# A change to a kernel

A Trainium2 kernel in raw Bass. Each change is traced through the code before it is run; then its result is given, and at the end why.

## The inputs

From the reference program:

~~~python
kernel_name = 'mk_xattn_ffn_d1_seqx_r4_6f6e0c'
~~~

The reference program's inputs, by name, type and shape:

~~~text
x: float32 [8, 512, 512]
ctx_512: float32 [8, 1601, 128]
L0_xattn_Wq: float32 [512, 512]
L0_xattn_Wkv_expand: float32 [1024, 128]
L0_xattn_Wout: float32 [512, 512]
L0_ffn_router_w: float32 [4096, 512]
L0_ffn_router_b: float32 [4096]
L0_ffn_expert_w: float32 [8, 512, 512]
L0_ffn_expert_b: float32 [8, 512]
~~~

## The kernel

This version passes the check below. Parts that the changes do not touch are left out, as marked.

~~~python
from contextlib import ExitStack
import concourse.bass as bass
from concourse import mybir
ALU = mybir.AluOpType
ACT = mybir.ActivationFunctionType
F32 = mybir.dt.float32
F32R = mybir.dt.float32r
BF16 = mybir.dt.bfloat16
AX_X = mybir.AxisListType.X
P = 128
B, S, H = 8, 512, 512
NH, HD = 16, 32
KC = H // P
QB = S // P
HC = P // HD
NE, O = 8, 512
# ... lines 17 to 22 left out
STACK = 3 * HD
SHIFT_ROWS = 2
# ... lines 25 to 28 left out
def build(nc, x, ctxT, wqT, wkvT, woT, routerT, router_b, expertT, expert_b, out):
    ctx = ExitStack()
    with ctx:
# ... lines 32 to 52 left out
        moments = keep("moments", [P, QB, 2], F32)
        rstd = keep("rstd", [P, QB], F32)
# ... lines 55 to 57 left out
        half = keep("half", [P, 1], F32)
        minus_half = keep("minus_half", [P, 1], F32)
        eps = keep("eps", [P, 1], F32)
# ... lines 61 to 63 left out
        wq_h = att("wq_h", [P, KC, H], F32R)
        wq_l = att("wq_l", [P, KC, H], F32R)
        wkv_h = att("wkv_h", [P, 2 * H], F32R)
        wkv_l = att("wkv_l", [P, 2 * H], F32R)
        xt = att("xt", [P, QB, H], F32)
        xnT_h = att("xnT_h", [P, KC, S], F32R)
        xnT_l = att("xnT_l", [P, KC, S], F32R)
        ctx_raw = att("ctx_raw", [P, S], F32)
        ctx_h = att("ctx_h", [P, S], F32R)
        ctx_l = att("ctx_l", [P, S], F32R)
        early = (att.at - keep.at) // (4 * KC * O)
        v_sb = att("v_sb", [P, QB, H], F32)
        qk = att("qk", [P, 4, S], F32R)
        QH, QL, KH, KL = range(4)
        qk_st = [att(f"qk_st{i}", [P, 2, HC, S], F32R) for i in range(KC)]
        pT_at = att.at
        pT = [att(f"pT{kb}", [P, HC, S - kb * P], F32) for kb in range(QB)]
# ... lines 81 to 86 left out
        future = att("future", [P, S], F32)
        ident_r = att("ident_r", [P, P], F32R, at=c_all_at)
        mask_r = att("mask_r", [P, P], F32R, at=c_all_at + 4 * P)
        acc = att("acc", [P, HC, S - P], F32)
        o_sb = [att(f"o_sb{i}", [P, S], F32) for i in range(3)]
        prep_at = att.at
        oT_h = att("oT_h", [P, KC, S], F32R)
        oT_l = att("oT_l", [P, KC, S], F32R)
        wo_h = att("wo_h", [P, KC, H], F32R)
        wo_l = att("wo_l", [P, KC, H], F32R)
        xr_at = att.at
        xr = att("xr", [P, 2, H], F32)
        qk_second = att("qk_second", [P, 4, S], F32R, at=prep_at + 4 * KC * S)
# ... lines 100 to 106 left out
        wq_raw = raw("wq_raw", [P, KC, H], F32)
        wkv_raw = raw("wkv_raw", [P, 2 * H], F32)
        wo_raw = raw("wo_raw", [P, KC, H], F32)
# ... lines 110 to 115 left out
        xb = [ffn(f"xb{i}", [P, H], F32) for i in range(2)]
        hT = [ffn(f"hT{i}", [P, 2, KC, P], F32R) for i in range(2)]
        slot = 4 * KC * O
        EARLY = 3
# ... lines 120 to 150 left out
        x1 = nc.dram_tensor("x1", [NT * P, H], F32, kind="Internal").ap()
        lg_all = nc.dram_tensor("lg_all", [NT * P, ND * O], F32, kind="Internal").ap()
        w_fix = nc.dram_tensor("w_fix", [NE, H, O], F32, kind="Internal").ap()
# ... lines 154 to 156 left out
        hT_all = nc.dram_tensor("hT_all", [NT * P, 2 * H], F32, kind="Internal").ap()
# ... lines 158 to 163 left out
        d_ps = ps[1]
        r_ps = d_ps[0:HC * QB, 0:P]
        last_o_ps, last_d_ps = j_ps
        first_x_ps = (j_ps[0], j_ps[1], o_ps, d_ps)
        first_k_ps, first_q_ps = e_ps[:, 0, :], e_ps[:, 1, :]
        l_ps = [pairs[i // 2][:, i % 2, :] for i in range(4)]
# ... lines 170 to 176 stand in the diff
            hT_mm hT_hi hT_lo lg_mm lg_ok lg_first0 lg_first1 lg_first2 lg_out_a lg_out_b lg_out_c lg_out_d lg_in0 lg_in1 top gap_ok th_ok second_ok u_ok w2_ok count first_step c_sum c_half c_ok
            ew_hi ew_lo hT_out0 hT_out1 xe_in0 xe_in1 hT_in0 hT_in1
            y_mm acc y_out
        """.split()
        names += [f"raw{e}_in" for e in range(NE)]
        names += [f"fix{k}_in" for k in range(ND)]
# ... lines 183 to 214 left out
        def f32(ap):
            return ap.bitcast(F32)
        def three(pe, dst, lh, ll, rh, rl, start, stop):
            pe.matmul(dst, lh, rh, start=start, stop=False)
            pe.matmul(dst, lh, rl, start=False, stop=False)
            return pe.matmul(dst, ll, rh, start=False, stop=stop)
# ... lines 221 to 270 left out
        NORMED = {"ln": "xn_ok", "ln2": "hn_ok"}
# ... lines 272 to 282 left out
        def spread(rows):
            return rows.rearrange("k o -> () k o").broadcast_to([P, rows.shape[0], O])
        def heads_of(n):
            return qk_second if isinstance(n, int) and n == 1 else qk
        def stack_head(queue, n, c, hh):
            done = f"first{hh // 2}" if isinstance(n, int) and n == 0 else f"stacked{hh // 2}"
            for g, (q, k) in enumerate(((QH, KH), (QL, KH), (QH, KL))):
                queue.dma_start(f32(qk_st[c][g * HD:(g + 1) * HD, :, hh]),
                                f32(heads_of(n)[hh * HD:(hh + 1) * HD, q:k + 1:k - q])).then_inc(s[done], 16)
        def wait_stacked(eng, n, pair):
            if isinstance(n, int) and n == 0:
# ... lines 294 to 306 stand in the diff
                sp.wait_ge(s["nm_lo"], n + 1)
                for k, part in enumerate((nm_h, nm_l)):
                    row = slice(STACK + k, STACK + k + 1)
                    sp.dma_start(f32(qk_st[c][row, 0].rearrange("p h (i q) -> p (h i) q", q=P)),
                                 f32(part[0:HC * QB, :])).then_inc(s["rows_in"], 16)
            def stack(n, c, heads=range(HC)):
                sp.wait_ge(s["k_hi"], n + 1)
                sp.wait_ge(s["k_lo"], n + 1)
                sp.wait_ge(s["q_hi"], n + 1)
                sp.wait_ge(s["q_lo"], n + 1)
                for hh in heads:
                    stack_head(sp, n, c, hh)
            def tokens(ap, b):
                return ap[b * S:(b + 1) * S, :].rearrange("(i p) h -> p i h", p=P)
            def load_x(b):
                sp.wait_ge(s["xT_mm"], b * QB)
                sp.dma_start(xt[:], tokens(x, b)).then_inc(s["x_in"], 16)
            def block(ap, b, i):
                return ap[b * S + i * P:b * S + (i + 1) * P, :]
# ... lines 326 to 333 left out
            def body(b, first, more, further):
                for c in range(KC):
# ... lines 336 to 340 left out
                    if c == 0 and more:
                        sp.wait_ge(s["ctx_split"], (b + 1) * 2)
                        sp.dma_start(ctx_raw[:], ctxT[(b + 1) * P:(b + 2) * P, :]).then_inc(s["ctx_in"], 16)
                    if not first:
# ... lines 345 to 347 left out
                        elif c == 1:
                            store_sum(b - 1, 0)
                            load_residual(b - 1, 2)
                        elif c == 2:
# ... lines 352 to 362 left out
                    if first and c == 1:
                        sp.wait_ge(s["prep_ok"], 3)
                        sp.dma_start(rows_less, neg_row[0:ND, :]).then_inc(s["prep_out"], 16)
                        for a in range(KC):
                            cols = slice(a * O, (a + 1) * O)
                            sp.dma_start(rows_neg[:, cols], neg_expert[0:NE, :]).then_inc(s["prep_out"], 16)
                        sp.dma_start(rows_bias, bias_row[0:ND, :]).then_inc(s["prep_out"], 16)
            def load_corrections(c):
                sp.wait_ge(s["shifted"], (NB - KC + c) * UNITS)
                rows, base, ks, done = ((rows_e, base_e, slice(0, EARLY), s["base_in"]) if c == 2 else
                                        (rows_l, base_l, slice(EARLY, ND), s["late_in"]))
                if c == 2:
                    sp.dma_start(base[:], RAW_BASE).then_inc(done, 16)
                sp.dma_start(rows[:, :, 1, :], spread(rows_less[ks, :])).then_inc(done, 16)
                sp.dma_start(rows[0:1, :, 0, :], rows_bias[ks, :].rearrange("k o -> () k o")).then_inc(done, 16)
                if c == 3:
                    sp.wait_ge(s["summed"], NB - 1)
                    sp.dma_start(base[:], RAW_BASE).then_inc(done, 16)
# ... lines 381 to 409 left out
            sp.dma_start(neg_row[0:ND, :], routerT[0, 0:1, :].broadcast_to([ND, O])).then_inc(s["prep_in"], 16)
            sp.dma_start(bias_row[0:ND, :], router_b[1:NE, :]).then_inc(s["prep_in"], 16)
            sp.dma_start(bias_base[0:ND, :], router_b[0:1, :].broadcast_to([ND, O])).then_inc(s["prep_in"], 16)
# ... lines 413 to 426 left out
            def store_logits(t, part, k, tile, a, b):
                sp.wait_ge(s["lg_ok"], t * ND + k)
                sp.dma_start(logits_of(t, a, b), tile).then_inc(s[f"lg_out_{part}"], 16)
# ... lines 430 to 497 left out
        def _(pe):
            def freed(task, k):
                for name in {"Q": ("q_hi", "q_lo"), "K": ("k_hi", "k_lo"), "V": ("v_ok",),
                             "LNT": ("xT_hi", "xT_lo"), "WO": ("x1_ok",)}[task]:
                    pe.wait_ge(s[name], k + 1)
            def norm_turn(g, i, bank):
                pe.wait_ge(s["xn_ok"], g + 1)
                for k in range(KC):
                    mm = pe.transpose(bank[:, k * P:(k + 1) * P], xt[:, i, k * P:(k + 1) * P], ident[:])
                mm.then_inc(s["xT_mm"], 1)
            def queries(n, c, k, bank=j_ps[1]):
                if c == 0 and k == 0:
                    pe.wait_ge(s["xT_hi"], n + QB)
                    pe.wait_ge(s["xT_lo"], n + QB)
                cols = slice(c * P, (c + 1) * P)
                mm = three(pe, bank[:], wq_h[:, k, cols], wq_l[:, k, cols], xnT_h[:, k, :], xnT_l[:, k, :],
                           k == 0, k == KC - 1)
                if k == KC - 1:
                    mm.then_inc(s["q_mm"], 1)
            def keys(c, b, bank):
                if c == 0:
                    pe.wait_ge(s["ctx_split"], (b + 1) * 2)
                cols = slice(c * P, (c + 1) * P)
                three(pe, bank[:], wkv_h[:, cols], wkv_l[:, cols], ctx_h[:], ctx_l[:], True, True)\
                    .then_inc(s["k_mm"], 1)
            def values(kb, bank=j_ps[0]):
                rows = slice(kb * P, (kb + 1) * P)
                three(pe, bank[:], ctx_h[:, rows], ctx_l[:, rows], wkv_h[:, H:2 * H], wkv_l[:, H:2 * H],
                      True, True)\
                    .then_inc(s["v_mm"], 1)
            def project_out(b, i, c, bank):
                rows = slice(i * P, (i + 1) * P)
                mm = three(pe, j_ps[bank][:], oT_h[:, c, rows], oT_l[:, c, rows], wo_h[:, c, :], wo_l[:, c, :],
                           c == 0, c == KC - 1)
                if c == KC - 1:
                    mm.then_inc(s["wo_mm"], 1)
            def scores(n, c, v, heads=(0, 1), mask=False):
# ... lines 535 to 539 left out
                for j in heads:
# ... lines 541 to 543 left out
                    mm = pe.matmul(s_ps[:, j, 0:w], qk_st[c][0:STACK, 0, hh, i * P:w], qk_st[c][0:STACK, 1, hh, 0:w],
                                   start=True, stop=not mask)
                    if not mask:
                        mm.then_inc(s["scores"], 1)
# ... lines 548 to 556 left out
            def shifted_scores(n, c, v, final=False):
                u = n * UNITS + v
                dst = s_ps if final and v % 2 else e_ps
                kb, pair = v // 2, v % 2
                w = S - kb * P
# ... lines 562 to 566 left out
                elif some(u):
                    pe.wait_ge(s["exps"], u)
                for j in range(2):
                    hh = 2 * pair + j
                    mm = pe.matmul(dst[:, j, 0:w], qk_st[c][0:STACK + SHIFT_ROWS, 1, hh, kb * P:(kb + 1) * P],
                                   qk_st[c][0:STACK + SHIFT_ROWS, 0, hh, kb * P:S], start=True, stop=not final)
                if final:
                    for j in range(2):
                        mm = pe.matmul(dst[:, j, 0:P], mask_r[:], ident_r[:], start=False, stop=True)
                mm.then_inc(s["shifted"], 1)
            def values_of(n, c, b, kb):
# ... lines 578 to 582 left out
                for hh in range(HC):
                    h = c * HC + hh
                    mm = pe.matmul(o_ps[hh * HD:(hh + 1) * HD, kb * P:S], v_sb[:, kb, h * HD:(h + 1) * HD],
                                   pT[kb][:, hh, :], start=(kb == 0), stop=(kb == QB - 1),
                                   tile_position=(0, hh * HD), skip_group_check=True)
                if kb > 0:
                    mm.then_inc(s["pv"], 1)
            def first_sums(n, turned):
# ... lines 591 to 593 left out
                for hh in range(HC):
                    mm = pe.matmul(d_ps[hh * HD:(hh + 1) * HD, 0:P], ones[:], pT[0][:, hh, 0:P],
                                   start=True, stop=True, tile_position=(0, hh * HD), skip_group_check=True)
                mm.then_inc(s["pv"], 1)
            def other_sums(n):
                pe.wait_ge(s["added"], (n + 1) * ADDS)
                for hh in range(HC):
                    mm = pe.matmul(d_ps[hh * HD:(hh + 1) * HD, P:S], ones[:], acc[:, hh, :],
                                   start=True, stop=True, tile_position=(0, hh * HD), skip_group_check=True)
                mm.then_inc(s["summed"], 1)
            def last_group(kb):
                n, c, b = NB - 1, KC - 1, B - 1
                pe.wait_ge(s["exps"], n * UNITS + 2 * kb + 2)
                if kb == 0:
                    pe.wait_ge(s["x1_ok"], b * QB)
                    freed("Q", n)
                for hh in range(HC):
                    h = c * HC + hh
                    pe.matmul(last_o_ps[hh * HD:(hh + 1) * HD, kb * P:S], v_sb[:, kb, h * HD:(h + 1) * HD],
                              pT[kb][:, hh, :], start=(kb == 0), stop=(kb == QB - 1),
                              tile_position=(0, hh * HD), skip_group_check=True)
                for hh in range(HC):
                    mm = pe.matmul(last_d_ps[hh * HD:(hh + 1) * HD, kb * P:S], ones[:], pT[kb][:, hh, :],
                                   start=(kb == 0), stop=(kb == QB - 1), tile_position=(0, hh * HD),
                                   skip_group_check=True)
                mm.then_inc(s["summed" if kb == QB - 1 else "pv"], 1)
# ... lines 620 to 623 left out
            def first_scores(v):
                i, pair = block_of(v), v % 2
                dst = e_ps if pair else s_ps
# ... lines 627 to 631 left out
                for j in range(2):
                    hh = 2 * pair + j
                    pe.matmul(dst[:, j, 0:w], qk_st[0][0:STACK, 0, hh, i * P:w], qk_st[0][0:STACK, 1, hh, 0:w],
                              start=True, stop=False)
                for j in range(2):
                    pe.matmul(dst[:, j, i * P:w], ident_r[:], mask_r[:], start=False, stop=True)\
                        .then_inc(s["scores"], 1)
# ... lines 639 to 663 stand in the diff
            freed("Q", 0)
            pe.wait_ge(s["const_r"], 2)
            for v in range(UNITS):
                first_scores(v)
                if v in (1, 2):
                    queries(2, 2, v + 1)
                if v == 4:
                    pe.wait_ge(s["v_ok"], 1)
                    values(2, o_ps)
            pe.wait_ge(s["v_ok"], 2)
            turn_maxima(0, 0)
            pe.wait_ge(s["v_ok"], 3)
            values(3, o_ps)
# ... lines 677 to 683 stand in the diff
                last = not more
                held = [("K", b * KC + AHEAD - 1), ("Q", b * KC + AHEAD - 1)]
                def take(bank, task, k):
                    freed(*held[bank])
                    held[bank] = (task, k)
                for c in range(KC):
# ... lines 690 to 699 left out
                    def turn_tokens(i):
                        take(1 - i % 2, "LNT", (b + 1) * QB + i)
                        norm_turn((b + 1) * QB + i, i, j_ps[1 - i % 2])
                    for v in range(UNITS):
# ... lines 704 to 712 left out
                        if v in QUERY and ahead:
                            if QUERY[v] == 0:
                                take(1, "Q", n + AHEAD)
                            queries(n + AHEAD, (c + AHEAD) % KC, QUERY[v])
# ... lines 717 to 749 left out
            def project_last(i, c):
                rows = slice(i * P, (i + 1) * P)
# ... lines 752 to 754 left out
                mm = three(pe, l_ps[i], oT_h[:, c, rows], oT_l[:, c, rows], wo_h[:, c, :], wo_l[:, c, :],
                           c == 0, c == KC - 1)
                if c == KC - 1:
                    mm.then_inc(s["wo_mm"], 1)
            def turn_block(t, i):
# ... lines 760 to 765 left out
                for k in range(KC):
                    mm = pe.transpose(h_ps[:, k * P:(k + 1) * P], xb[i][:, k * P:(k + 1) * P], ident[:])
                mm.then_inc(s["hT_mm"], 1)
            over_batches(pe, body, epilogue)
            def first_three():
                for n, (k, i) in enumerate(FIRST_ORDER):
# ... lines 772 to 779 left out
                    elif n < 2 + QB:
# ... lines 781 to 783 left out
                    for c in range(KC):
                        if n == 0 and c == KC // 2:
                            turn_block(1, 1)
                        mm = three(pe, first_bank(n), hT_h[i][:, c], hT_l[i][:, c], w_h[:, k, c, :],
                                   w_l[:, k, c, :], c == 0, c == KC - 1)
                    mm.then_inc(s["lg_mm"], 1)
# ... lines 790 to 793 left out
            def route(t, i, more):
                pe.wait_ge(s["hT_hi"], t + 1)
                pe.wait_ge(s["hT_lo"], t + 1)
                for k in range(ND):
# ... lines 798 to 800 left out
                    for c in range(KC):
                        mm = three(pe, bank, hT_h[i][:, c], hT_l[i][:, c], w_h[:, k, c, :], w_l[:, k, c, :],
                                   c == 0, c == KC - 1)
                    mm.then_inc(s["lg_mm"], 1)
# ... lines 805 to 814 left out
            def experts(t, i, pair, loading):
                pe.wait_ge(s[f"hT_in{i}"], (pair + 1) * 16)
                for e in range(NE):
# ... lines 818 to 824 left out
                    for k in range(KC):
                        mm = three(pe, l_ps[e % 4], hT_h[i][:, k], hT_l[i][:, k], w_h[:, e, k, :],
                                   w_l[:, e, k, :], k == 0, k == KC - 1)
                    mm.then_inc(s["y_mm"], 1)
# ... lines 829 to 836 left out
        def _(act):
            def load_router(k):
                if k == 0:
                    act.wait_ge(s["q_mm"], NB)
                    act.wait_ge(s["k_mm"], NB)
                    act.wait_ge(s["v_mm"], B * QB)
                act.dma_start(w_raw[:, k], raw_router(k)).then_inc(s[f"fix{k}_in"], 16)
            def hi_router(k):
                if k == 0:
                    for pair in range(2):
# ... lines 847 to 855 stand in the diff
                    .then_inc(s["xT_hi"], 1)
            def hi_of(n, part, name, bank):
                act.wait_ge(s[name + "_mm"], n + 1)
                if not isinstance(n, int) or n >= 2:
                    if isinstance(n, int) and n == 2:
                        wait_stacked(act, 0, 0)
                        wait_stacked(act, 0, 1)
                    wait_stacked(act, n - 1, 0)
                    wait_stacked(act, n - 1, 1)
                act.activation(heads_of(n)[:, part], bank[:], ACT.Copy, scale=SCALE if name == "q" else 1.0)\
                    .then_inc(s[name + "_hi"], 1)
            def hi_shift(n):
# ... lines 868 to 870 left out
                act.activation(nm_h[0:HC * QB, :], r_ps, ACT.Copy).then_inc(s["nm_hi"], 1)
            def hi_outputs(n, c, b):
# ... lines 873 to 875 left out
                act.activation(oT_h[:, c, :], o_sb[OUT_BUF[c]][:], ACT.Copy).then_inc(s["o_hi"], 1)
# ... lines 877 to 886 left out
            def norm_tokens(g, i):
                act.wait_ge(s["ln_nb"], g + 1 - QB)
                act.activation(xt[:, i, :], xt[:, i, :], ACT.Identity, scale=rstd[:, i:i + 1], bias=nmean[:, i:i + 1])\
                    .then_inc(s["xn_ok"], 1)
            act.preload_act_table_set("natural_log_exp_and_others")
            def stack(n, heads):
                act.wait_ge(s["k_hi"], n + 1)
                act.wait_ge(s["k_lo"], n + 1)
                act.wait_ge(s["q_hi"], n + 1)
                act.wait_ge(s["q_lo"], n + 1)
                for hh in heads:
                    stack_head(act, n, n, hh)
# ... lines 899 to 919 stand in the diff
            hi_shift(0)
            first_values(3, o_ps)
            for i in range(QB):
# ... lines 923 to 932 stand in the diff
                    n = b * KC + c
                    ahead = more or c == 0
                    for v in range(UNITS):
                        u = n * UNITS + v
                        kb, pair = v // 2, 2 * (v % 2)
                        src = s_ps if last and c == KC - 1 and v % 2 else e_ps
# ... lines 939 to 942 left out
                        act.activation(pT[kb][:, pair:pair + 2, :], src[:, :, 0:S - kb * P], ACT.Exp, bias=zero[:])\
                            .then_inc(s["exps"], 1)
                        if c == 0 and v in VALUE and not first:
# ... lines 946 to 949 left out
                            act.activation(v_sb[:, kv, :], j_ps[0][:], ACT.Copy).then_inc(s["v_ok"], 1)
                        if QUERY.get(v) == KC - 1 and ahead:
                            hi_of(n + AHEAD, QH, "q", j_ps[1])
# ... lines 953 to 955 left out
                        if v == key_step(c) and ahead:
                            hi_of(n + AHEAD, KH, "k", j_ps[key_bank(c)])
# ... lines 958 to 980 left out
            def hi_block(t, i):
# ... lines 982 to 985 left out
                act.activation(hT_h[i], h_ps[:].rearrange("p (k q) -> p k q", k=KC), ACT.Copy).then_inc(s["hT_hi"], 1)
# ... lines 987 to 1007 left out
            def load_logits(t):
                if t < FIRST:
                    act.wait_ge(s[f"lg_first{t}"], 3 * 16)
                else:
                    for part in "abc":
                        act.wait_ge(s[f"lg_out_{part}"], (t + 1 - FIRST) * 16)
# ... lines 1014 to 1022 left out
            def tanh_gap(t):
# ... lines 1024 to 1031 left out
                act.activation(w2[:], w2[:], ACT.Identity, scale=-0.5, bias=half[:]).then_inc(s["w2_ok"], 1)
            def hi_expert(e):
# ... lines 1034 to 1036 left out
                act.activation(w_h[:, e], w_raw[:, e], ACT.Copy).then_inc(s["ew_hi"], 1)
            def normed(t, i):
                act.wait_ge(s["ln2_nb"], t - 1)
                act.activation(xb[i][:, 1:H], xb[i][:, 1:H], ACT.Identity, scale=rstd[:, i:i + 1],
                               bias=nbias[:, i:i + 1])\
                    .then_inc(s["hn_ok"], 1)
            def copy_logits(t, k):
                act.wait_ge(s["lg_mm"], t * ND + k + 1)
                if t < NT - 2:
# ... lines 1046 to 1049 left out
                    dst = ev_c[:] if k == 6 else (ev_a, ev_b)[k // 3][:, k % 3, :]
                else:
# ... lines 1052 to 1061 left out
                    dst = (ev_a[:, 0, :], ev_a[:, 1, :], ev_a[:, 2, :], ev_d[:, 0, :], ev_d[:, 1, :], ev_c[:],
                           ev_a[:, 0, :])[k]
                act.activation(dst, l_ps[k % 4], ACT.Copy).then_inc(s["lg_ok"], 1)
# ... lines 1065 to 1067 left out
            def copy_first(n, k, i):
# ... lines 1069 to 1071 left out
                act.activation(ev_first[i][:, k % 3, :], first_bank(n), ACT.Copy).then_inc(s["lg_ok"], 1)
# ... lines 1073 to 1146 left out
        def _(dve):
            def statistics(g, slot, src, name):
                dve.bn_stats(stats[:, slot, :], src).then_inc(s[name + "_st"], 1)
            def mean_variance(g, slot, name):
                dve.wait_ge(s[name + "_st"], g + 1)
                if some(g + 1 - SLOTS[name]):
                    dve.wait_ge(s[NORMED[name]], g + 1 - SLOTS[name])
                dve.memset(turn[:], 0.0)
                dve.bn_aggr(moments[:, slot, :], stats[:, slot, :]).then_inc(s[name + "_var"], 1)
            def normed(g, slot, src, dst, name, ok):
# ... lines 1157 to 1167 stand in the diff
            def norm_block(i):
                normed(i, i, xt[:, i, :], xt[:, i, :], "ln", "xn_ok")
            def turned_tokens(g, i, bank):
                dve.wait_ge(s["xT_hi"], g + 1)
                cols = slice(i * P, (i + 1) * P)
                dve.tensor_tensor(xnT_l[:, :, cols], bank[:].rearrange("p (k q) -> p k q", k=KC),
                                  f32(xnT_h[:, :, cols]), ALU.subtract).then_inc(s["xT_lo"], 1)
            def lo_of(n, part, name, bank):
                dve.wait_ge(s[name + "_hi"], n + 1)
                full, heads = bank, heads_of(n)
                hi = f32(heads[:, part - 1])
                if name == "q":
                    dve.scalar_tensor_tensor(heads[:, part], full[:], SCALE, hi, ALU.mult, ALU.subtract)\
                        .then_inc(s["q_lo"], 1)
                else:
                    dve.tensor_tensor(heads[:, part], full[:], hi, ALU.subtract).then_inc(s["k_lo"], 1)
            def maxima(n, c, v, mask=False):
# ... lines 1185 to 1193 left out
                for j in range(0 if mask else 2):
# ... lines 1195 to 1197 left out
                    dve.tensor_tensor_reduce(row, row, future[:, S - (i + 1) * P:S], -1.0, -MASKED, ALU.add, ALU.min,
                                             accum_out=nmax[:, c % 2, at:at + 1]).then_inc(s["negmax"], 1)
            def lo_shift(n):
# ... lines 1201 to 1203 left out
                rows = slice(0, HC * QB)
                dve.tensor_tensor(nm_l[rows, :], r_ps, f32(nm_h[rows, :]), ALU.subtract).then_inc(s["nm_lo"], 1)
            def refined(n, c, totals=d_ps):
# ... lines 1207 to 1210 left out
                dve.scalar_tensor_tensor(o[:], totals[:], 2.0, o[:], ALU.add, ALU.mult).then_inc(s["refined"], 1)
# ... lines 1212 to 1215 left out
            def residual(b, i, bank):
                dve.wait_ge(s[f"xr_in{i % 2}"], (b * (QB // 2) + i // 2 + 1) * 16)
                dve.wait_ge(s["wo_mm"], b * QB + i + 1)
                dve.tensor_tensor(xr[:, i % 2, :], j_ps[bank][:], xr[:, i % 2, :], ALU.add).then_inc(s["x1_ok"], 1)
            def residual_last(i):
                if i < 2:
                    dve.wait_ge(s[f"xr_in{i}"], ((B - 1) * (QB // 2) + 1) * 16)
                else:
                    dve.wait_ge(s[f"xs_in{i % 2}"], 16)
                dve.wait_ge(s["wo_mm"], (B - 1) * QB + i + 1)
                dve.tensor_tensor(last_sum(i), l_ps[i], last_sum(i), ALU.add).then_inc(s["x1_ok"], 1)
            for i in range(QB):
# ... lines 1228 to 1241 stand in the diff
            for i in range(2, QB):
                block_statistics(1, i)
            def first_maxima(v):
                i, pair = block_of(v), v % 2
                at = 2 * pair * QB + i
                dve.wait_ge(s["scores"], 2 * v + 2)
# ... lines 1248 to 1252 left out
            lo_of(2, QL, "q", j_ps[1])
            lo_of(2, KL, "k", j_ps[0])
            dve.wait_ge(s["const_mask"], 1)
            for v in range(LEAD):
                maxima(1, 1, v)
            def body(b, first, more, further):
                last = not more
                for c in range(KC):
                    n = b * KC + c
                    ahead = more or c == 0
                    for v in range(UNITS):
# ... lines 1264 to 1273 left out
                        if (c, v) == key_rest(c) and ahead:
                            lo_of(n + AHEAD, KL, "k", j_ps[key_bank(c)])
# ... lines 1276 to 1283 left out
                        if QUERY.get(v) == KC - 1 and ahead:
                            lo_of(n + AHEAD, QL, "q", j_ps[1])
# ... lines 1286 to 1308 left out
            def fix_router(k, q):
                half = slice(q % 2 * (KC // 2), (q % 2 + 1) * (KC // 2))
                w = w_raw[:, k, half]
# ... lines 1312 to 1319 left out
                if q < 2:
                    dve.tensor_tensor(w, w, base[:, half], ALU.subtract).then_inc(s["fw_fix"], 1)
                elif q < 4:
                    dve.wait_ge(s["fw_fix"], k * FIXES + q - 1)
                    row = rows[:, j, 1:2, :].broadcast_to([P, KC // 2, O])
                    dve.tensor_tensor(w, w, row, ALU.add).then_inc(s["fw_fix"], 1)
# ... lines 1326 to 1346 left out
            def lo_block(t, i):
                dve.wait_ge(s["hT_hi"], t + 1)
                dve.tensor_tensor(hT_l[i], h_ps[:].rearrange("p (k q) -> p k q", k=KC), f32(hT_h[i]),
                                  ALU.subtract).then_inc(s["hT_lo"], 1)
# ... lines 1351 to 1353 left out
            def norm2(t, i):
                normed(t, i, xb[i][:, 1:H], xb[i][:, 1:H], "ln2", "hn_ok")
            def lo_router(e):
                dve.wait_ge(s["fw_hi"], e + 1)
                dve.tensor_tensor(w_l[:, e], w_raw[:, e], f32(w_h[:, e]), ALU.subtract).then_inc(s["fw_lo"], 1)
# ... lines 1359 to 1361 left out
            def best_two(t, piece):
# ... lines 1363 to 1377 left out
                else:
# ... lines 1379 to 1388 left out
                    dve.tensor_tensor(gap, tree[:, 8], second[:], ALU.subtract).then_inc(s["gap_ok"], 1)
# ... lines 1390 to 1393 left out
            def finish_c(t, i, step):
                if step == 0:
                    dve.tensor_scalar(c_taken[:, i, NE - 1:NE], th_sum[:, i:i + 1], -0.5, 0.5 * O, ALU.mult, ALU.add)\
                        .then_inc(s["c_half"], 1)
                    dve.wait_ge(s["first_step"], (t + 1) * FIRSTS)
                    dve.tensor_tensor(c_first[:, 1:NE], tanh_sum[:, i, 1:NE], sign_sum[:, i, 1:NE], ALU.add)\
                        .then_inc(s["c_half"], 1)
                elif step == 1:
                    dve.wait_ge(s["c_half"], t * 4 + 1)
                    dve.wait_ge(s["c_sum"], (t + 1) * SUMS)
                    dve.tensor_tensor(c_diff[:, 1:NE], c_taken[:, i, 1:NE], c_taken[:, i, 0:NE - 1], ALU.subtract)\
                        .then_inc(s["c_half"], 1)
                elif step == 2:
                    dve.wait_ge(s["c_half"], t * 4 + 3)
                    dve.scalar_tensor_tensor(c_all[:, t, 1:NE], c_first[:, 1:NE],
                                             0.5, c_diff[:, 1:NE], ALU.mult, ALU.add, accum_out=c_rest[:])\
                        .then_inc(s["c_half"], 1)
                else:
                    dve.wait_ge(s["c_half"], (t + 1) * 4)
                    dve.tensor_scalar(c_all[:, t, 0:1], c_rest[:], -1.0, float(O),
                                      ALU.mult, ALU.add).then_inc(s["c_ok"], 1)
            def weigh(t, e):
                i = t % 2
                at = t * COUNTS
                if e < NE - 1:
# ... lines 1419 to 1424 left out
                    dve.scalar_tensor_tensor(taken_ps[(e + 1) % 2], counted, 0.0, taken_ps[e % 2],
                                             ALU.is_equal, ALU.add).then_inc(s["count"], 1)
# ... lines 1427 to 1462 left out
            def lo_expert(e):
                dve.wait_ge(s["ew_hi"], e + 1)
                dve.tensor_tensor(w_l[:, e], w_raw[:, e], f32(w_h[:, e]), ALU.subtract).then_inc(s["ew_lo"], 1)
            def expert(t, e):
# ... lines 1467 to 1473 left out
                dve.scalar_tensor_tensor(xb[i][:], l_ps[e % 4], c_all[:, t, e:e + 1], xb[i][:], ALU.mult,
                                         ALU.add).then_inc(s["acc"], 1)
# ... lines 1476 to 1486 left out
        def _(pool):
            pool.memset(ident[:], 0.0).then_inc(s["const_z"], 1)
            pool.memset(future[:], 0.0).then_inc(s["const_z"], 1)
            pool.memset(minus_half[:], -0.5).then_inc(s["const_z"], 1)
            pool.memset(minus_one[:], -1.0).then_inc(s["const_z"], 1)
            pool.memset(half[:], 0.5).then_inc(s["const_z"], 1)
            pool.memset(eps[:], EPS).then_inc(s["const_z"], 1)
            pool.memset(zero[:], 0.0).then_inc(s["const_z"], 1)
            pool.memset(ones[:], 1.0).then_inc(s["const_z"], 1)
            pool.wait_ge(s["const_z"], 8)
            pool.affine_select(out=ident[:], in_=ident[:], compare_op=ALU.not_equal, fill=1.0, base=0,
                               pattern=[[-1, P]], channel_multiplier=1).then_inc(s["const_one"], 1)
            diagonal = future[:, S - P:S]
            pool.affine_select(out=diagonal, in_=diagonal, compare_op=ALU.is_ge, fill=MASKED, base=0,
                               pattern=[[-1, P]], channel_multiplier=1).then_inc(s["const_mask"], 1)
            pool.wait_ge(s["const_one"], 1)
# ... lines 1503 to 1516 stand in the diff
                    if some(k):
                        pool.wait_ge(s["st_ones"], k)
                    pool.memset(f32(qk_st[k][rows, 1]), 1.0).then_inc(s["st_ones"], 1)
                pool.wait_ge(s["st_ones"], groups[-1] + 1)
            def lo_outputs(n, c):
                pool.wait_ge(s["o_hi"], n + 1)
                pool.tensor_tensor(oT_l[:, c, :], o_sb[OUT_BUF[c]][:], f32(oT_h[:, c, :]), ALU.subtract)\
                    .then_inc(s["o_lo"], 1)
            def deviation(g, slot, name):
# ... lines 1526 to 1530 left out
                r = rstd[:, slot:slot + 1]
                pool.tensor_tensor(r, moments[:, slot, 1:2], eps[:], ALU.add).then_inc(s[name + "_rs"], 1)
                pool.wait_ge(s[name + "_rs"], g * 2 + 1)
                pool.tensor_tensor(r, r, minus_half[:], ALU.pow).then_inc(s[name + "_rs"], 1)
            def offset(t, i, name, out):
                pool.wait_ge(s[name + "_rs"], (t + 1) * 2)
                pool.tensor_tensor(out[:, i:i + 1], moments[:, i, 0:1], rstd[:, i:i + 1], ALU.mult)\
                    .then_inc(s[name + "_nm"], 1)
# ... lines 1539 to 1566 stand in the diff
                offset(g, i, "ln", nmean)
            def add(n, v):
                kb, pair = v // 2, 2 * (v % 2)
                at = n * ADDS + v - 2
                heads = slice(pair, pair + 2)
                if kb == 1:
                    if some(n):
                        pool.wait_ge(s["summed"], n)
                    pool.tensor_tensor(acc[:, heads, :], pT[0][:, heads, P:S], pT[1][:, heads, :], ALU.add)\
                        .then_inc(s["added"], 1)
                else:
                    pool.wait_ge(s["added"], at - 1)
                    cols = slice((kb - 1) * P, S - P)
                    pool.tensor_tensor(acc[:, heads, cols], acc[:, heads, cols], pT[kb][:, heads, :], ALU.add)\
# ... lines 1581 to 1590 left out
            router_rows = slice(0, ND)
            pool.tensor_tensor(neg_row[router_rows, :], neg_row[router_rows, :], own_row[router_rows, :], ALU.subtract)\
                .then_inc(s["prep_ok"], 1)
            pool.tensor_tensor(bias_row[router_rows, :], bias_row[router_rows, :], bias_base[router_rows, :],
                               ALU.subtract).then_inc(s["prep_ok"], 1)
            def whole(w):
                return w.rearrange("(p a) o -> p (a o)", p=P)
            def copy_weight(at, k, src):
                if at:
                    pool.wait_ge(s["fixed"], at * 16)
                pool.dma_start(w_fix[k], src).then_inc(s["fixed"], 16)
            def add_row(at, k):
                pool.wait_ge(s["prep_out"], PREPARED)
                pool.wait_ge(s["fixed"], at * 16)
                pool.dma_start(whole(w_fix[k]), rows_neg[k:k + 1, :].broadcast_to([P, KC * O]), accum_op=ALU.add,
# ... lines 1606 to 1612 left out
            def body(b, first, more, further):
                for c in range(KC):
                    n = b * KC + c
                    for v in range(UNITS):
                        if n < NB - 1:
                            hide_future(n * UNITS + v, v // 2, v)
                        if v >= 2 and n < NB - 1:
                            pool.wait_ge(s["causal"], n * UNITS + v + 1)
                            add(n, v)
                        if v == 0 and c == 1 and more:
                            split_context(b + 1)
# ... lines 1624 to 1640 left out
            def less_second(t):
                pool.wait_ge(s["second_ok"], t + 1)
                for e in range(1, NE):
                    pool.tensor_tensor(logits[t % 2][:, e - 1, :], logits[t % 2][:, e - 1, :], second[:], ALU.subtract)\
                        .then_inc(s["u_ok"], 1)
            done = 0
            for t in range(NT):
# ... lines 1648 to 1657 left out
                done += len(ranked)
            for t in range(done, NT):
                less_second(t)
_OUT = "out_0_dram"
def kernel(x, ctx_512, L0_xattn_Wq, L0_xattn_Wkv_expand, L0_xattn_Wout, L0_ffn_router_w, L0_ffn_router_b,
# ... lines 1663 to 1666 left out
    arrays = {
        "x": np.asarray(x).reshape(B * S, H),
        "ctxT": np.asarray(ctx_512)[:, :S, :].transpose(0, 2, 1).reshape(B * P, S),
        "wqT": np.asarray(L0_xattn_Wq).T,
        "wkvT": np.asarray(L0_xattn_Wkv_expand).T,
        "woT": np.asarray(L0_xattn_Wout).T,
        "routerT": np.asarray(L0_ffn_router_w).reshape(O, NE, H).transpose(2, 1, 0),
# ... lines 1674 to 1681 left out
    out = nc.dram_tensor(_OUT, (B * S, H), F32, kind="ExternalOutput").ap()
# ... lines 1683 to 1685 left out
~~~

## The check

Each version is built for the chip and then run in the instruction-level simulator with its race detector on. The run must end, and the outputs must be finite and agree with the reference within bounds. A version can fail by a data race, a semaphore race, a deadlock, NaN or inf, wrong values, a read of memory that it has not written, or a refusal by the build. The simulator fills memory that was never written with NaN and refuses most reads of bytes that still belong to an earlier tile. The race detector takes semaphore waits and drains, with what follows from them, as order. Queue order serves between TensorE's matmuls and transposes, except in the row-tile case below; on another engine it does not order a compute instruction's write after an earlier compute instruction's read, whatever the distance. It also counts as data races, when nothing orders them, two engines on one PSUM bank and 32-partition quadrant, reads included; two matmuls from different row tiles of one tiling mode into one bank and quadrant; and two Pool instructions in which different Q7 cores both read or both write the same 16 partitions, the cores being counted from each operand's start partition. A wait on an engine's compute instruction covers its earlier compute instructions. Most reads of SBUF or PSUM bytes last written under another tensor's name are refused, padding included.

## Change 1, to the kernel above

~~~diff
--- before.py
+++ after.py
@@ -170,7 +170,7 @@
         h_ps = ps[0]
         taken_ps = [ps[1][:], ps[2][:]]
         names = """
-            const_z const_one const_mask const_r wkv_in wq_in wo_in w_hi wk_lo wq_lo w_lo wo_lo x_in ctx_in ln_st ln_var ln_rs ln_nm ln_nb xn_ok xT_mm xT_hi xT_lo ctx_split q_mm q_hi q_lo
+            const_z const_one const_mask const_r wk_in wv_in wq0_in wq_in wo_in wk_hi wq0_hi wq1_hi wq_hi wv_hi wo_hi wk_lo wq0_lo wq1_lo wq_lo wv_lo wo_lo x0_in x1_in x2_in x_in ctx_in ln_st ln_var ln_rs ln_nm ln_nb xn_ok xT_mm xT_hi xT_lo ctx_split q_mm q_hi q_lo
             k_mm k_hi k_lo first0 first1 stacked0 stacked1 st_ones v_mm v_ok scores negmax turned nm_hi nm_lo rows_in shifted exps causal added pv summed
             logs recips refined o_ok o_hi o_lo wo_mm x1_ok xr_in0 xr_in1 xs_in0 xs_in1 x1_out0 x1_out1
             fw_hi fw_lo prep_in prep_ok prep_out base_in late_in fw_fix fixed fix_erows one_ok xb_in0 xb_in1 ln2_st ln2_var ln2_rs ln2_nm ln2_nb hn_ok
@@ -294,13 +294,20 @@
                 eng.wait_ge(s[f"first{pair}"], 16 * STACK_DMAS)
             else:
                 eng.wait_ge(s[f"stacked{pair}"], n * (16 * STACK_DMAS))
+        FIRST_X = ("x0_in", "x1_in", "x2_in", "x_in")
+        KEYS, VALUES = slice(0, H), slice(H, 2 * H)
+        CHUNK0, CHUNK1, CHUNKS = slice(0, P), slice(P, 2 * P), slice(2 * P, H)
         block = ctx.enter_context(nc.Block())
         @block.sync
         def _(sp):
-            sp.dma_start(xt[:], x[0:S, :].rearrange("(i p) h -> p i h", p=P)).then_inc(s["x_in"], 16)
+            for i in range(QB):
+                sp.dma_start(xt[:, i, :], x[i * P:(i + 1) * P, :]).then_inc(s[FIRST_X[i]], 16)
             sp.dma_start(ctx_raw[:], ctxT[0:P, :]).then_inc(s["ctx_in"], 16)
-            sp.dma_start(wkv_raw[:], wkvT).then_inc(s["wkv_in"], 16)
-            sp.dma_start(wq_raw[:], wqT.rearrange("(c p) n -> p c n", p=P)).then_inc(s["wq_in"], 16)
+            wq_rows = wqT.rearrange("(c p) n -> p c n", p=P)
+            sp.dma_start(wkv_raw[:, KEYS], wkvT[:, KEYS]).then_inc(s["wk_in"], 16)
+            sp.dma_start(wq_raw[:, :, CHUNK0], wq_rows[:, :, CHUNK0]).then_inc(s["wq0_in"], 16)
+            sp.dma_start(wq_raw[:, :, P:H], wq_rows[:, :, P:H]).then_inc(s["wq_in"], 16)
+            sp.dma_start(wkv_raw[:, VALUES], wkvT[:, VALUES]).then_inc(s["wv_in"], 16)
             sp.dma_start(wo_raw[:], woT.rearrange("(c p) n -> p c n", p=P)).then_inc(s["wo_in"], 16)
             def rows(n, c):
                 sp.wait_ge(s["nm_hi"], n + 1)
@@ -639,25 +646,38 @@
             pe.wait_ge(s["const_one"], 1)
             for i in range(QB):
                 norm_turn(i, i, first_x_ps[i])
-            pe.wait_ge(s["w_hi"], 1)
+            pe.wait_ge(s["wk_hi"], 1)
             pe.wait_ge(s["wk_lo"], 1)
             keys(0, 0, first_k_ps)
-            freed("LNT", 0)
+            pe.wait_ge(s["wq0_hi"], 1)
+            for half in range(2):
+                pe.wait_ge(s["xT_hi"], 2 * half + 2)
+                pe.wait_ge(s["xT_lo"], 2 * half + 2)
+                part = slice(half * 2 * P, (half + 1) * 2 * P)
+                for k in range(KC):
+                    pe.matmul(first_q_ps[:, part], wq_h[:, k, CHUNK0], xnT_h[:, k, part], start=(k == 0), stop=False,
+                              skip_group_check=True)
+                    pe.matmul(first_q_ps[:, part], wq_h[:, k, CHUNK0], xnT_l[:, k, part], start=False, stop=False,
+                              skip_group_check=True)
+            pe.wait_ge(s["wq0_lo"], 1)
+            for k in range(KC):
+                mm = pe.matmul(first_q_ps, wq_l[:, k, CHUNK0], xnT_h[:, k, :], start=False, stop=(k == KC - 1),
+                               skip_group_check=True)
+            mm.then_inc(s["q_mm"], 1)
             keys(1, 0, j_ps[0])
-            pe.wait_ge(s["w_hi"], 3)
-            pe.wait_ge(s["wq_lo"], 1)
-            for k in range(KC):
-                if k == KC // 2:
-                    pe.wait_ge(s["w_lo"], 1)
-                queries(0, 0, k, first_q_ps)
+            pe.wait_ge(s["wq1_hi"], 1)
+            pe.wait_ge(s["wq1_lo"], 1)
             for k in range(KC):
                 queries(1, 1, k)
             freed("K", 1)
             keys(2, 0, j_ps[0])
-            pe.wait_ge(s["w_lo"], 2)
+            pe.wait_ge(s["wv_hi"], 1)
+            pe.wait_ge(s["wv_lo"], 1)
             values(0, o_ps)
             values(1, d_ps)
             freed("Q", 1)
+            pe.wait_ge(s["wq_hi"], 1)
+            pe.wait_ge(s["wq_lo"], 1)
             for k in range(2):
                 queries(2, 2, k)
             freed("K", 0)
@@ -677,7 +697,7 @@
             for v in range(LEAD):
                 scores(1, 1, v, (0, 1) if v < LEAD - 1 else (0,))
             pe.wait_ge(s["st_ones"], KC)
-            pe.wait_ge(s["w_hi"], 4)
+            pe.wait_ge(s["wo_hi"], 1)
             pe.wait_ge(s["wo_lo"], 1)
             pe.wait_ge(s["v_ok"], QB)
             def body(b, first, more, further):
@@ -847,9 +867,9 @@
                         wait_stacked(act, NB - 1, pair)
                 act.wait_ge(s["fw_fix"], (k + 1) * FIXES)
                 act.activation(w_h[:, k], w_raw[:, k], ACT.Copy).then_inc(s["fw_hi"], 1)
-            def hi_weight(dst, src, name):
-                act.wait_ge(s[name], 16)
-                act.activation(dst[:], src[:], ACT.Copy).then_inc(s["w_hi"], 1)
+            def hi_weight(dst, src, loaded, done):
+                act.wait_ge(s[loaded], 16)
+                act.activation(dst, src, ACT.Copy).then_inc(s[done], 1)
             def turned_tokens(g, i, bank):
                 act.wait_ge(s["xT_mm"], g + 1)
                 act.activation(xnT_h[:, :, i * P:(i + 1) * P], bank[:].rearrange("p (k q) -> p k q", k=KC), ACT.Copy)\
@@ -899,21 +919,25 @@
             def first_values(kb, bank):
                 act.wait_ge(s["v_mm"], kb + 1)
                 act.activation(v_sb[:, kb, :], bank[:], ACT.Copy).then_inc(s["v_ok"], 1)
-            hi_weight(wkv_h, wkv_raw, "wkv_in")
-            hi_weight(wq_h[:, 0:KC // 2], wq_raw[:, 0:KC // 2], "wq_in")
-            hi_weight(wq_h[:, KC // 2:KC], wq_raw[:, KC // 2:KC], "wq_in")
+            act.wait_ge(s["ctx_in"], 16)
+            act.activation(ctx_h[:], ctx_raw[:], ACT.Copy).then_inc(s["ctx_split"], 1)
+            hi_weight(wkv_h[:, KEYS], wkv_raw[:, KEYS], "wk_in", "wk_hi")
+            hi_weight(wq_h[:, :, CHUNK0], wq_raw[:, :, CHUNK0], "wq0_in", "wq0_hi")
             for i in range(QB):
                 turned_tokens(i, i, first_x_ps[i])
+            hi_weight(wq_h[:, :, CHUNK1], wq_raw[:, :, CHUNK1], "wq_in", "wq1_hi")
             hi_of(0, KH, "k", first_k_ps)
+            hi_weight(wq_h[:, :, CHUNKS], wq_raw[:, :, CHUNKS], "wq_in", "wq_hi")
+            hi_weight(wkv_h[:, VALUES], wkv_raw[:, VALUES], "wv_in", "wv_hi")
+            hi_of(0, QH, "q", first_q_ps)
             hi_of(1, KH, "k", j_ps[0])
-            hi_weight(wo_h, wo_raw, "wo_in")
-            hi_of(0, QH, "q", first_q_ps)
             stack(0, (1,))
             hi_of(1, QH, "q", j_ps[1])
             stack(0, (3,))
             stack(1, (1, 3))
             first_values(0, o_ps)
             first_values(1, d_ps)
+            hi_weight(wo_h[:], wo_raw[:], "wo_in", "wo_hi")
             hi_of(2, QH, "q", j_ps[1])
             hi_of(2, KH, "k", j_ps[0])
             first_values(2, o_ps)
@@ -923,10 +947,8 @@
                 norm_tokens(QB + i, i)
             act.wait_ge(s["prep_in"], 5 * 16)
             act.activation(neg_expert[0:NE, :], neg_expert[0:NE, :], ACT.Copy, scale=-1.0).then_inc(s["prep_ok"], 1)
-            act.wait_ge(s["w_lo"], 2)
-            act.wait_ge(s["wk_lo"], 1)
-            act.wait_ge(s["wq_lo"], 1)
-            act.wait_ge(s["wo_lo"], 1)
+            for name in ("wk_lo", "wq0_lo", "wq1_lo", "wq_lo", "wv_lo", "wo_lo"):
+                act.wait_ge(s[name], 1)
             def body(b, first, more, further):
                 last = not more
                 for c in range(KC):
@@ -1157,11 +1179,13 @@
                 dve.wait_ge(s[name + "_rs"], (g + 1) * 2)
                 dve.tensor_scalar(dst, src, moments[:, slot, 0:1], rstd[:, slot:slot + 1], ALU.subtract, ALU.mult)\
                     .then_inc(s[ok], 1)
-            def lo_weight(n, dst, src, hi, done):
-                dve.wait_ge(s["w_hi"], n)
+            def lo_weight(made, dst, src, hi, done):
+                dve.wait_ge(s[made], 1)
                 dve.tensor_tensor(dst, src, f32(hi), ALU.subtract).then_inc(s[done], 1)
             def block_statistics(b, i):
-                if i == 0:
+                if b == 0:
+                    dve.wait_ge(s[FIRST_X[i]], 16)
+                elif i == 0:
                     dve.wait_ge(s["x_in"], (b + 1) * 16)
                 statistics(b * QB + i, i, xt[:, i, :], "ln")
                 mean_variance(b * QB + i, i, "ln")
@@ -1228,14 +1252,12 @@
                 block_statistics(0, i)
             for i in range(QB):
                 norm_block(i)
-            lo_weight(1, wkv_l[:, 0:H], wkv_raw[:, 0:H], wkv_h[:, 0:H], "wk_lo")
-            first_half = slice(0, KC // 2)
-            lo_weight(2, wq_l[:, first_half], wq_raw[:, first_half], wq_h[:, first_half], "wq_lo")
+            lo_weight("wk_hi", wkv_l[:, KEYS], wkv_raw[:, KEYS], wkv_h[:, KEYS], "wk_lo")
             for i in range(QB):
                 turned_tokens(i, i, first_x_ps[i])
             lo_of(0, KL, "k", first_k_ps)
+            lo_of(0, QL, "q", first_q_ps)
             lo_of(1, KL, "k", j_ps[0])
-            lo_of(0, QL, "q", first_q_ps)
             for i in range(2):
                 block_statistics(1, i)
             lo_of(1, QL, "q", j_ps[1])
@@ -1503,14 +1525,16 @@
             pool.wait_ge(s["const_mask"], 1)
             pool.tensor_tensor(ident_r[:], ident[:], zero[:].broadcast_to([P, P]), ALU.add).then_inc(s["const_r"], 1)
             pool.tensor_tensor(mask_r[:], diagonal, zero[:].broadcast_to([P, P]), ALU.add).then_inc(s["const_r"], 1)
+            def lo_context(b):
+                pool.wait_ge(s["ctx_split"], b * 2 + 1)
+                pool.tensor_tensor(ctx_l[:], ctx_raw[:], f32(ctx_h[:]), ALU.subtract).then_inc(s["ctx_split"], 1)
             def split_context(b):
                 pool.wait_ge(s["ctx_in"], (b + 1) * 16)
                 if some(b * KC):
                     pool.wait_ge(s["k_mm"], b * KC)
                     pool.wait_ge(s["v_mm"], b * QB)
                 pool.tensor_tensor(ctx_h[:], ctx_raw[:], zero[:].broadcast_to([P, S]), ALU.add).then_inc(s["ctx_split"], 1)
-                pool.wait_ge(s["ctx_split"], b * 2 + 1)
-                pool.tensor_tensor(ctx_l[:], ctx_raw[:], f32(ctx_h[:]), ALU.subtract).then_inc(s["ctx_split"], 1)
+                lo_context(b)
             def constants(groups):
                 rows = slice(STACK, STACK + SHIFT_ROWS)
                 for k in groups:
@@ -1539,28 +1563,30 @@
                 pool.wait_ge(s[name + "_nm"], t + 1 - SLOTS[name])
                 pool.tensor_tensor(out[:, i:i + 1], out[:, i:i + 1], minus_one[:], ALU.mult)\
                     .then_inc(s[name + "_nb"], 1)
+            def first_deviations(half):
+                cols = slice(2 * half, 2 * half + 2)
+                pool.wait_ge(s["ln_var"], 2 * half + 2)
+                pool.tensor_tensor(rstd[:, cols], moments[:, cols, 1], eps[:].broadcast_to([P, 2]), ALU.add)\
+                    .then_inc(s["ln_rs"], 1)
+                pool.wait_ge(s["ln_rs"], 4 * half + 1)
+                pool.tensor_tensor(rstd[:, cols], rstd[:, cols], minus_half[:].broadcast_to([P, 2]), ALU.pow)\
+                    .then_inc(s["ln_rs"], 3)
+            def lo_weight(made, dst, src, hi, done):
+                pool.wait_ge(s[made], 1)
+                pool.tensor_tensor(dst, src, f32(hi), ALU.subtract).then_inc(s[done], 1)
+            first_deviations(0)
+            first_deviations(1)
+            pool.wait_ge(s["wk_lo"], 1)
+            lo_context(0)
+            for cols, made, done in ((CHUNK0, "wq0_hi", "wq0_lo"), (CHUNK1, "wq1_hi", "wq1_lo"), (CHUNKS, "wq_hi", "wq_lo")):
+                lo_weight(made, wq_l[:, :, cols], wq_raw[:, :, cols], wq_h[:, :, cols], done)
+            lo_weight("wv_hi", wkv_l[:, VALUES], wkv_raw[:, VALUES], wkv_h[:, VALUES], "wv_lo")
             pool.wait_ge(s["const_r"], 2)
-            constants((0, 1))
-            split_context(0)
-            def first_deviations():
-                pool.wait_ge(s["ln_var"], QB)
-                pool.tensor_tensor(rstd[:], moments[:, :, 1], eps[:].broadcast_to([P, QB]), ALU.add).then_inc(s["ln_rs"], 1)
-                pool.wait_ge(s["ln_rs"], 1)
-                pool.tensor_tensor(rstd[:], rstd[:], minus_half[:].broadcast_to([P, QB]), ALU.pow)\
-                    .then_inc(s["ln_rs"], 2 * QB - 1)
-            first_deviations()
-            second_half = slice(KC // 2, KC)
-            pool.wait_ge(s["wq_lo"], 1)
-            pool.wait_ge(s["w_hi"], 3)
-            pool.tensor_tensor(wq_l[:, second_half], wq_raw[:, second_half], f32(wq_h[:, second_half]), ALU.subtract)\
-                .then_inc(s["w_lo"], 1)
-            pool.tensor_tensor(wkv_l[:, H:2 * H], wkv_raw[:, H:2 * H], f32(wkv_h[:, H:2 * H]), ALU.subtract)\
-                .then_inc(s["w_lo"], 1)
-            pool.wait_ge(s["w_hi"], 4)
-            pool.tensor_tensor(wo_l[:], wo_raw[:], f32(wo_h[:]), ALU.subtract).then_inc(s["wo_lo"], 1)
-            pool.wait_ge(s["w_lo"], 2)
+            for name in ("wq0_lo", "wq1_lo", "wq_lo", "wv_lo"):
+                pool.wait_ge(s[name], 1)
+            constants(range(KC))
+            lo_weight("wo_hi", wo_l[:], wo_raw[:], wo_h[:], "wo_lo")
             pool.wait_ge(s["wo_lo"], 1)
-            constants((2, 3))
             def scales(b, i):
                 g = b * QB + i
                 deviation(g, i, "ln")
~~~

### Trace

1. Diff, in order.
 - Names: `w_hi`, `w_lo`, `wkv_in` go; per-piece names (`wk_*`, `wq0_*`, `wq1_*`, `wq_*`, `wv_*`, `wo_*`) and `x0_in..x2_in` come.
 - SP: `xt` loads as four DMAs, `wkv_raw` as two, `wq_raw` as two.
 - PE: the first Q group into `first_q_ps` is split into two column halves plus a closing pass; `keys(1)` now follows it; waits are renamed.
 - PE, before body: `w_hi` 4 becomes `wo_hi` 1.
 - ACT: writes `ctx_h` for batch 0; splits weights by columns; moves the `wo` split later; the waits before body become a list of six.
 - DVE: `lo_weight` takes a name; per-block x waits; `wq_l` is dropped; `lo_of(0, QL)` precedes `lo_of(1, KL)`.
 - Pool: `first_deviations` in halves, `lo_context`, all `wq_l` and `wv` low parts, `constants(range(KC))`, then `wo_l`.

2. Loads of x. Blocks 0..3 signal `x0_in`, `x1_in`, `x2_in`, `x_in`, each 16. `block_statistics(0, i)` waits on `FIRST_X[i]`. Batch 1 waits `x_in` for 32: 16 from block 3 plus 16 from `load_x(1)`. The latter is issued after `xT_mm` 4, which follows all four norms, so no two x DMAs fill one count together.

3. `ln_rs`. Half 0: Pool waits `ln_var` 2, adds (1), waits 1, pow (+3 = 4). Half 1: waits `ln_var` 4, adds (5), waits `4*1+1` = 5, pow (8). DVE `normed` waits 2, 4, 6, 8 for g = 0..3. Waits 2 and 4 pass at 4, after `rstd[:, 0:2]`; waits 6 and 8 pass at 8. The total equals 2*QB, which later batches expect. DVE writes moments slots 2 and 3 while Pool reads 0 and 1: disjoint bytes.

4. Context. ACT waits `ctx_in` 16, writes `ctx_h`, `ctx_split` = 1. Pool `lo_context(0)` waits 1 and makes it 2. PE `keys(0, 0, ...)` waits 2, and SP refills `ctx_raw` only after 2. Batch 1 adds 3 and 4 from Pool. Both writers are ordered by Pool's own wait.

5. Could the start form a cycle? Pool's deviations precede its `wk_lo` wait. DVE norms all blocks, then makes `wk_lo` from `wk_hi`, which ACT makes from a DMA alone. PE turns four blocks; ACT and DVE evacuate them. PE's `wq0_lo` needs Pool after `lo_context`, which needs only `wk_lo` and ACT. `q_mm` 1 comes before `k_mm` 2 on PE, and ACT takes `hi_of(0, QH)` before `hi_of(1, KH)`, with DVE in the same order. `freed("K", 1)` is then met. No cycle shows.

6. Weight columns. Query chunk 0 uses `wq0_hi`/`wq0_lo`; `queries(1, 1)` uses 128:256 with `wq1_*`; `queries(2, 2)` uses 256:384 with `wq_hi`/`wq_lo`, which cover 256:512. Values wait `wv_hi` and `wv_lo`. The second wq DMA covers P:H, so one `wq_in` serves both later pieces. Every piece has a writer before its reader.

7. Removed PE waits: `freed("LNT", 0)` asked `xT_hi` and `xT_lo` for 1. Half 1 now waits both for 4 before `keys(1, 0, j_ps[0])`, so `j_ps[0]`, `j_ps[1]`, `o_ps` and `d_ps` are all evacuated before reuse.

8. Raw reuse: can `constants(range(KC))` strike `wo_raw` before `wo_l` reads it? The placement of `raw` is left out. The three raws take 8 + 4 + 8 = 20 KiB, and the four pT tiles 8 + 6 + 4 + 2 = 20 KiB, which hints at `pT_at`, away from `qk_st`, but the printed lines do not prove it. ACT's six low-part waits precede its pT writes in body.

9. Pool cores: `constants` starts at partition 96, unlike its neighbours. Before it Pool waits `wq0_lo`, `wq1_lo`, `wq_lo`, `wv_lo` and `const_r` 2; after it `constants` ends with a wait on `st_ones` 4. Both sides are fenced.

10. Now PSUM in the new Q group. `first_q_ps` is `e_ps[:, 1, :]`, S = 512 fp32, one 2 KiB bank. Output is 128 partitions, so all four quadrants. Half 0, part 0:256, k = 0: `start=(k == 0)` clears the bank's bits, writes columns 0:256 and sets their bits. Seven more matmuls add; columns 0:256 hold hi·hi + hi·lo over all k.

11. Half 1, part 256:512, k = 0: `start=True` again. What happens to the bits of 0:256? The Trainium skill's PSUM page says a first-flag matmul clears the written bits of the whole 2 KiB bank in the quadrants it writes, not merely of its own columns, leaving the data. So bits 0:256 are now clear, data kept. Columns 256:512 are written and summed through k = 3, with bits set.

12. Closing pass, k = 0: `pe.matmul(first_q_ps, wq_l[:, k, CHUNK0], xnT_h[:, k, :], start=False, ...)` over 0:512. Columns 256:512 have set bits and add. Columns 0:256 have clear bits, so the output overwrites the large sum and sets the bits. k = 1..3 then add only more low-part products. Result for queries 0..255: wq_l·x alone, the rounding remainder of the weights. The hi·hi term is gone.

13. Does anything restore or refuse it? No matmul repeats those terms. `skip_group_check=True` stands on every one of these matmuls, so the group check is switched off here. The order within PE is fixed, so this occurs on every schedule. Only finite numbers are involved, since the overwriting products are finite.

14. Consequence: `hi_of(0, QH)` and `lo_of(0, QL)` split this bank faithfully. Heads 0..3 of batch 0, tokens 0..255, get q near zero, so their attention is nearly uniform over allowed keys. That goes through `wo`, the residual, the router and the experts to the output. The size of the error against the bound cannot be computed here, but losing the main term of q for four of sixteen heads is far above fp32 split error.

15. Weighing. The counts, waits and core fences close; step 8 leaves a placement unseen and unlikely. The bit clear of steps 11 and 12 is certain on every schedule and raises no error of its own. The forecast is wrong, finite values.

Verdict before the run: it gives wrong values (chance of passing: 4 in 100).

### Result

The version passed the check.

## Why change 1 passed

A near version failed with a data race:

~~~text
RaceCondition: Serialization hazard (Pool instruction with Q7 core 6 writing SBUF partitions 96-111 then Pool instruction with Q7 core 0 writing SBUF partitions 96-111): the earlier instruction is Pool instruction #26 and engine Pool is only synchronized with Pool instructions through #22 when the current instruction issues; two Q7 cores both reading, or both writing, the same 16 SBUF partitions at the same time can corrupt data and hang the Pool engine (seen on trn2 hardware). Make the Pool engine wait for the earlier instruction's completion before it issues the current one.
Earlier instruction:
[cut]
~~~

From that version to this one:

~~~diff
--- before.py
+++ after.py
@@ -1583,8 +1583,9 @@
             lo_weight("wv_hi", wkv_l[:, VALUES], wkv_raw[:, VALUES], wkv_h[:, VALUES], "wv_lo")
             pool.wait_ge(s["const_r"], 2)
+            for name in ("wq0_lo", "wq1_lo", "wq_lo", "wv_lo"):
+                pool.wait_ge(s[name], 1)
             constants(range(KC))
             lo_weight("wo_hi", wo_l[:], wo_raw[:], wo_h[:], "wo_lo")
-            for name in ("wq0_lo", "wq1_lo", "wq_lo", "wv_lo", "wo_lo"):
-                pool.wait_ge(s[name], 1)
+            pool.wait_ge(s["wo_lo"], 1)
             def scales(b, i):
                 g = b * QB + i
~~~

The place that could easily break is `constants(range(KC))`. Its memsets write `qk_st` rows from `STACK`, partition 96, so Q7 core 0 is counted from there. In the low-part subtractions, which start at partition 0, core 6 serves 96-111.

The near version reached those memsets with only `pool.wait_ge(s["const_r"], 2)` just before, which covers earlier Pool work only. Its message names core 6, then core 0, both writing 96-111, with Pool instruction #26 unfenced. The earlier instruction is likely the `wv_lo` subtraction; the message names no lines.

The passing version waits `wq0_lo`, `wq1_lo`, `wq_lo` and `wv_lo` first. Pool makes all four, and a wait on a compute instruction covers its engine's earlier compute instructions. After the memsets, the wait on `st_ones` at 4 fences the `wo_lo` subtraction. The old kernel waited `w_lo` 2 and `wo_lo` before `constants((2, 3))`. The rule comes from the message and the stated check.

The PSUM group in `first_q_ps` also passed, but no output explains why. The Trainium skill's PSUM page says a second `first_mm` clears written bits over the whole 2 KiB bank. Either the simulator clears less, or the bounds absorb the loss; which is not run. By that page, trn2 would lose the main term of columns 0:256 (not run).

The trace in hindsight. Steps 11 to 14 carried the wrong forecast. From `start=(k == 0)` in half 1 they took the bank-wide clear, a rule measured on the chip, as what the checker would do. Nothing printed says over what region the check's start flag clears the written bits.

Step 14 admitted that the error could not be computed against the bound, then called it far above split error; that comparison says nothing about the check's bound. The affected share is one chunk of four heads, 256 tokens, one batch of eight. "Certain on every schedule" in step 15 and a 4 percent chance were too firm for a rule and a bound both unconfirmed. The printed code alone does not show which explanation holds, though the hazard for the chip was worth naming.

Step 9 was right and met the near version's fault: start partition 96, the four waits before, `st_ones` 4 after. The counts in steps 3, 4 and 8 hold on recount.

To carry over. When Pool work is reordered around a memset that starts at partition 96, check that Pool waits for its own full-partition instructions before it. When one PSUM bank's group is split into column halves with two start flags, reckon with the bank-wide clear, and keep the loss it causes apart from what the check's bound is known to refuse.
